# A change to a kernel

A Trainium2 kernel in raw Bass. Each change is traced through the code before it is run; then its result is given, and at the end why.

## The inputs

From the reference program:

~~~python
kernel_name = 'mk_vit_tower_postln_d1_tok_img1024_r4_00a3bc'
~~~

The reference program's inputs, by name, type and shape:

~~~text
x: float32 [64, 3, 96, 96]
L0_tok_W: float32 [256, 768]
L0_tok_b: float32 [256]
L0_tok_cls_token: float32 [1, 1, 256]
L0_tok_pos_embed: float32 [1, 37, 256]
L0_attn_Wq: float32 [256, 1024]
L0_attn_Wkv: float32 [256, 2048]
L0_attn_Wout: float32 [1024, 256]
L0_attn_b_out: float32 [256]
L0_attn_pos_emb: float32 [64, 64]
L0_ffn_router_w: float32 [256, 8]
L0_ffn_gate_w: float32 [8, 256, 256]
L0_ffn_up_w: float32 [8, 256, 256]
L0_ffn_down_w: float32 [8, 256, 256]
L0_ffn_shared_gate_w: float32 [256, 512]
L0_ffn_shared_up_w: float32 [256, 512]
L0_ffn_shared_down_w: float32 [512, 256]
~~~

## The kernel

This version passes the check below. Parts that the changes do not touch are left out, as marked.

~~~python
from contextlib import ExitStack
import concourse.bass as bass
from concourse import mybir
ALU = mybir.AluOpType
ACT = mybir.ActivationFunctionType
F32 = mybir.dt.float32
I16 = mybir.dt.int16
I32 = mybir.dt.int32
U32 = mybir.dt.uint32
AX_X = mybir.AxisListType.X
def vit_tower(nc, x, tok_w, tok_b, cls_token, pos_embed, wq, wkv, wout, b_out, cope_emb,
              router_w, gate_w, up_w, down_w, sh_gate_w, sh_up_w, sh_down_w, out):
    P = 128
    IMGS, CH, SIDE, _ = x.shape
    EMB, PD = tok_w.shape
# ... lines 16 to 18 left out
    KE = EMB // P
# ... lines 20 to 24 left out
    NEXP, _, FF = gate_w.shape
    SH = sh_gate_w.shape[1] // FF
    TOPK = 2
    TPG = 3
    ROWS = TPG * TOK
    G = -(-IMGS // TPG)
# ... lines 31 to 35 left out
    SCALE = float(DH) ** -0.5
    RNE = 12582912.0
    EPS = 1e-5
    SHIFTS = [32, 16, 8, 4, 2]
    REC = EMB + TOPK
    TOKENS = G * ROWS
    CAP = -(-G * ROWS // P) * P
    NT = (TOPK * G * ROWS - NEXP) // P + NEXP
    SLOTS = NEXP * CAP + NT * P
    assert NT % 4 == 2 and NEXP == 8 and SLOTS % P == 0 and G % 4 == 2
    assert TOK + 1 < 64 and FF == 256 and EMB == 256 and ROWS <= P
    with ExitStack() as ctx:
        def sb(name, shape, dt=F32):
            return ctx.enter_context(nc.sbuf_tensor(name, shape, dt))
        def sem(name):
            return ctx.enter_context(nc.semaphore(name))
        tokT = sb("tokT", [P, KP, EMB])
        wq_sb = sb("wq_sb", [P, KE, INNER])
        wkv_sb = sb("wkv_sb", [P, KE, 2 * INNER])
        wout_sb = sb("wout_sb", [P, FT, EMB])
        gu_sb = sb("gu_sb", [P, NEXP, KE, 2, FF])
        down_sb = sb("down_sb", [P, NEXP, KE, EMB])
        sgu_sb = sb("sgu_sb", [P, SH, KE, 2, FF])
        sdown_sb = sb("sdown_sb", [P, SH * KE, EMB])
        rw_sb = sb("rw_sb", [P, KE, NEXP])
        bout_b = sb("bout_b", [P, EMB])
        pe_nat = sb("pe_nat", [TOK + 2, EMB])
# ... lines 63 to 70 left out
        iota8 = sb("iota8", [P, NEXP])
# ... lines 72 to 76 left out
        htok = sb("htok", [P, EMB])
# ... lines 78 to 102 left out
        res1 = sb("res1", [P, EMB])
        h1 = sb("h1", [P, EMB])
# ... lines 105 to 110 left out
        rlg = sb("rlg", [P, NEXP])
        rexp = sb("rexp", [P, NEXP])
        rsum = sb("rsum", [P, 1])
        rinv = sb("rinv", [P, 1])
        rsc = sb("rsc", [P, NEXP])
        top = sb("top", [P, 8])
        topi = sb("topi", [P, 8], U32)
        topf = sb("topf", [P, 8])
        c1 = sb("c1", [P, NEXP])
        c2 = sb("c2", [P, NEXP])
        chosen = sb("chosen", [P, NEXP])
        earlier = sb("earlier", [P, NEXP])
        slot8 = sb("slot8", [P, NEXP])
        pick = sb("pick", [P, TOPK, NEXP])
        slotf = sb("slotf", [P, TOPK])
        idf = sb("idf", [P, 1])
        ids = sb("ids", [P, TOPK], U32)
        rec = sb("rec", [P, REC])
        slotu = sb("slotu", [P, TOPK], U32)
# ... lines 130 to 134 left out
        ones = sb("ones", [P, P])
        slot0 = sb("slot0", [P, NEXP])
        no_ids = sb("no_ids", [P, SLOTS // P], U32)
        tile_no = sb("tile_no", [P, NT])
        past = sb("past", [P, NT, NEXP])
        cnt = sb("cnt", [P, 3, NEXP])
        tl = sb("tl", [P, 3, NT])
        AT_ONCE = 6
        names = sb("names", [P, NT // 4])
        tile_experts = sb("tile_experts", [P, NT // 4], I32)
        tile_slot = sb("tile_slot", [P, NT], I32)
# ... lines 146 to 150 left out
        y_sb = spare[:, 4 * P:4 * P + 2 * EMB].rearrange("p (i e) -> p i e", i=2)
        xg = attn[:].rearrange("p h b j -> p (h b j)")[:, :4 * EMB].rearrange("p (b e) -> p b e", b=4)
        NB = 4
        last_a = wkv_sb[:].rearrange("p k n -> p (k n)")
        yc = last_a[:, :2 * NB * EMB].rearrange("p (b j e) -> p b j e", b=NB, j=TOPK)
        resc = last_a[:, 2 * NB * EMB:3 * NB * EMB].rearrange("p (b e) -> p b e", b=NB)
        outc = last_a[:, 3 * NB * EMB:].rearrange("p (b e) -> p b e", b=NB)
# ... lines 158 to 162 left out
        h1_d = nc.dram_tensor("h1_d", [TOPK * TOKENS, EMB], F32, kind="Internal").ap()
        rec_d = nc.dram_tensor("rec_d", [TOKENS, REC], F32, kind="Internal").ap()
        ids_d = nc.dram_tensor("ids_d", [SLOTS, 1], U32, kind="Internal").ap()
        y_d = nc.dram_tensor("y_d", [TOPK * TOKENS, EMB], F32, kind="Internal").ap()
# ... lines 167 to 169 left out
        ps_s = ctx.enter_context(nc.psum_tensor("ps_s", [P, 512], F32))
        ps_acc = ctx.enter_context(nc.psum_tensor("ps_acc", [P, 512], F32))
# ... lines 172 to 175 left out
        w_ffn = sem("w_ffn")
# ... lines 177 to 208 left out
        proj_done = sem("proj_done")
        res1_done = sem("res1_done")
        var1 = sem("var1")
        rstd1 = sem("rstd1")
        h1_ready = sem("h1_ready")
        h1t_done = sem("h1t_done")
        h1t_sb = sem("h1t_sb")
        rout_done = sem("rout_done")
        rlg_ready = sem("rlg_ready")
        rexp_ready = sem("rexp_ready")
        gu_done = sem("gu_done")
        thg_ready = sem("thg_ready")
        hid_ready = sem("hid_ready")
        hidt_done = sem("hidt_done")
        hidt_sb = sem("hidt_sb")
        ffn_done = sem("ffn_done")
# ... lines 225 to 230 stand in the diff
        ids_stored = sem("ids_stored")
        ids_left = sem("ids_left")
        ids_zeroed = sem("ids_zeroed")
        counted = sem("counted")
        tiles_ready = sem("tiles_ready")
        ids_taken = sem("ids_taken")
        ids_kept = sem("ids_kept")
        xg_zeroed = sem("xg_zeroed")
        tile_ids = [sem(f"tile_ids_{i}") for i in range(4)]
        tile_x = [sem(f"tile_x_{i}") for i in range(4)]
        tile_xt = sem("tile_xt")
        tile_xt_sb = sem("tile_xt_sb")
        tile_gu = sem("tile_gu")
        tile_tanh = sem("tile_tanh")
        tile_hid = sem("tile_hid")
        tile_hidt = sem("tile_hidt")
        tile_hidt_sb = sem("tile_hidt_sb")
        tile_y = sem("tile_y")
        tile_y_sb = sem("tile_y_sb")
        tile_stored = [sem(f"tile_stored_{i}") for i in range(4)]
        rec_in = [sem(f"rec_in_{i}") for i in range(NB)]
        res2_done = sem("res2_done")
        var2 = sem("var2")
        rstd2 = sem("rstd2")
        out_ready = sem("out_ready")
        stored = [sem(f"stored_{i}") for i in range(NB)]
        dve_tab = sem("dve_tab")
        dve_tile = sem("dve_tile")
        dve_last = sem("dve_last")
        dve_attn = sem("dve_attn")
        dve_soft = sem("dve_soft")
# ... lines 262 to 268 stand in the diff
            return isinstance(g, int) and g == 0
        x_rows = x.rearrange("b c (r i) w -> (b c r) (i w)", i=PATCH)
        out_rows = out.rearrange("b t e -> (b t) e")
        def split(t, a0, a1):
            return t[:ROWS, :, a0:a1].rearrange("p (k h) a -> p k h a", h=4)
        def halves(t, a0, a1):
            return t[:ROWS, :, a0:a1].rearrange("p (k h) a -> p k h a", h=HB)
        def apart(eng):
            eng.nop(nofuse=True)
        block = ctx.enter_context(nc.Block())
        @block.sync
        def _(sp):
            def load_x(g, row):
                if not first(g):
                    sp.wait_ge(xp_ready, g)
                sp.dma_start(x_sb[:, :], x_rows[bass.ds(row, XR), :]).then_inc(x_in, 16)
            def store_rows(g, row):
# ... lines 286 to 291 stand in the diff
            load_x(0, 0)
            sp.dma_start(pe_nat[:TOK, :], pos_embed[0]).then_inc(w_small, 16)
            sp.dma_start(pe_nat[TOK:TOK + 1, :], tok_b.rearrange("(a e) -> a e", a=1)).then_inc(w_small, 16)
            sp.dma_start(pe_nat[TOK + 1:, :], cls_token[0]).then_inc(w_small, 16)
            for h in range(2):
                sp.dma_start(cope_nat[DH * h:DH * h + DH, :], cope_emb).then_inc(w_small, 16)
            sp.dma_start(wq_sb[:, :, :], wq.rearrange("(t p) n -> p t n", p=P)).then_inc(w_q, 16)
            sp.dma_start(wkv_sb[:, :, :], wkv.rearrange("(t p) n -> p t n", p=P)).then_inc(w_kv, 16)
            sp.dma_start(wout_sb[:, :, :], wout.rearrange("(t p) n -> p t n", p=P)).then_inc(w_o, 16)
            load_x(1, XR)
            sp.dma_start(bout_b[:, :], b_out.partition_broadcast(P)).then_inc(w_o, 16)
            sp.dma_start(rw_sb[:, :, :], router_w.rearrange("(t p) e -> p t e", p=P)).then_inc(w_ffn, 16)
            for t in range(KE):
                rows = slice(P * t, P * t + P)
                for j, w in enumerate((sh_gate_w, sh_up_w)):
                    sp.dma_start(sgu_sb[:, :, t, j, :], w[rows, :].rearrange("p (s f) -> p s f", f=FF)
                                 ).then_inc(w_ffn, 16)
                for j, w in enumerate((gate_w, up_w)):
                    sp.dma_start(gu_sb[:, :, t, j, :], w[:, rows, :].rearrange("e p f -> p e f")
                                 ).then_inc(w_ffn, 16)
                sp.dma_start(down_sb[:, :, t, :], down_w[:, rows, :].rearrange("e p n -> p e n")
                             ).then_inc(w_ffn, 16)
            sp.dma_start(sdown_sb[:, :, :], sh_down_w.rearrange("(t p) n -> p t n", p=P)).then_inc(w_ffn, 16)
            sp.wait_ge(consts, N_CONSTS)
            sp.dma_start(ids_d.rearrange("(p n) o -> p (n o)", p=P), no_ids[:, :]).then_inc(ids_zeroed, 16)
# ... lines 317 to 325 stand in the diff
            sp.wait_ge(tiles_ready, 1)
# ... lines 327 to 332 stand in the diff
                    sp.wait_ge(ids_taken, t + 1)
                    load_ids(t + 4, b)
            for t in range(NT - 6, NT - 4):
                sp.wait_ge(ids_taken, t + 1)
                load_ids(t + 4, t % 4)
            by_token = y_d.rearrange("(j n) e -> n j e", j=TOPK)
            def load_rec(g, row, b):
                sp.dma_start(recc[:ROWS, b], rec_d[bass.ds(row, ROWS), :]).then_inc(rec_in[b], 16)
                sp.dma_start(yc[:ROWS, b], by_token[bass.ds(row, ROWS)]).then_inc(rec_in[b], 16)
            sp.wait_ge(rec_stored, 16 * G + 1)
            for b in range(4):
                sp.wait_ge(tile_stored[b], 16 * -(-(NT - b) // 4))
            for g in range(NB):
                load_rec(g, g * ROWS, g)
            with sp.Fori(1, G // NB) as four:
                for b in range(NB):
# ... lines 349 to 355 left out
            sp.wait_ge(h1_stored, 16 * TOPK * G)
        N_W_FFN = 16 * (2 + 5 * KE)
        @block.gpsimd
        def _(pool):
# ... lines 360 to 365 left out
            nc.gpsimd.iota(iota8[:], pattern=[[1, NEXP]], base=0, channel_multiplier=0,
                           allow_small_or_imprecise_dtypes=True).then_inc(consts, 1)
            nc.gpsimd.memset(ones[:], 1.0).then_inc(consts, 1)
            nc.gpsimd.memset(earlier_than[:], 1.0).then_inc(consts, 1)
            nc.gpsimd.memset(earlier[:], 0.0).then_inc(consts, 1)
            nc.gpsimd.memset(no_ids[:], TOPK * TOKENS).then_inc(consts, 1)
            for table, pattern, row in ((slot0, [[CAP, NEXP]], 0), (tile_no, [[1, NT]], 0), (idf, [[0, 1]], 1)):
                nc.gpsimd.iota(table[:], pattern=pattern, base=0, channel_multiplier=row,
# ... lines 374 to 377 left out
            nc.gpsimd.affine_select(out=same_img[:], in_=same_img[:], compare_op=ALU.is_ge, fill=0.0, base=0,
# ... lines 379 to 383 left out
            nc.gpsimd.affine_select(out=same_img[:], in_=same_img[:], compare_op=ALU.is_ge, fill=0.0,
                                    base=TOK - 1, pattern=[[TOK, TPG], [0, TOK]],
                                    channel_multiplier=-1).then_inc(consts, 1)
            def regroup(g):
                pool.wait_ge(x_in, g * 16 + 16)
                if not first(g):
                    pool.wait_ge(xt_done, g * 2)
                apart(pool)
                nc.gpsimd.tensor_copy(xp_sb[:, :, :].rearrange("p r (i w) -> p r i w", w=PATCH),
                                      x_sb[:, :].rearrange("p (i r w) -> p r i w", r=NPH, w=PATCH)
                                      ).then_inc(xp_ready, 1)
            def stage1(g):
                pool.wait_ge(ht_sb, g + 1)
                if first(g):
                    pool.wait_ge(w_o, 32)
                nc.gpsimd.tensor_tensor(htok[:ROWS], htok[:ROWS], bout_b[:ROWS], ALU.add).then_inc(htok_ready, 1)
            def norm(g, var, ve, rs, rstd):
# ... lines 401 to 407 stand in the diff
                        ids_d[:, :], bass.IndirectOffsetOnAxis(ap=slotu[:ROWS, j:j + 1], axis=0),
                        ids[:ROWS, j:j + 1], None).then_inc(ids_stored, 16)
            def numbers_left(f):
                if not first(f):
                    pool.wait_ge(ids_stored, f * 16 * TOPK)
                apart(pool)
                pool.nop().then_inc(ids_left, 1)
            regroup(0)
            regroup(1)
            stage1(0)
            pool.wait_ge(ids_zeroed, 16)
            def middle(t):
                if not isinstance(t, int) or t < G - 1:
                    regroup(t + 1)
                norm(t - 1, var1, ve1, rs1, rstd1)
                stage1(t)
# ... lines 424 to 432 left out
            LAST_ID = TOPK * TOKENS - 1
# ... lines 434 to 455 left out
            pool.wait_ge(h1_stored, 16 * TOPK * G)
# ... lines 457 to 469 left out
            with pool.Fori(1, NT // 4 - 1) as four:
# ... lines 471 to 473 left out
            for t in range(NT - 6, NT):
                if t + 2 < NT:
                    keep_ids(t + 2, (t + 2) // 4, (t + 2) % 4)
                scatter_y(t, t % 4)
            def norm_last(pair):
                pool.wait_ge(var2, pair + 1)
                of = bass.ds(pair * 2, 2)
                nc.gpsimd.tensor_tensor(rsc2[:ROWS, of], vec[:ROWS, of], neg_half[:ROWS].to_broadcast([ROWS, 2]),
# ... lines 482 to 485 left out
        def _(pe):
            def patches(g):
                if not first(g):
                    pe.wait_ge(v_ready, g * 2 - 1)
                if not isinstance(g, int) or g > 1:
# ... lines 491 to 493 left out
                for half, bank in enumerate([ps_s, ps_acc]):
# ... lines 495 to 531 left out
            def v_part(g, s):
                if s == 0 and not first(g):
                    pe.wait_ge(sum_read, g)
# ... lines 535 to 557 left out
            def attend(g, ahead):
# ... lines 559 to 574 left out
                            mm = nc.tensor.matmul(ps_e[odd * DH:odd * DH + DH, half,
                                                       f % 4 * ROWS:(f % 4 + 1) * ROWS],
                                                  v_sb[:ROWS, h * DH:h * DH + DH], attnT[:ROWS, h],
                                                  start=True, stop=True)
                    mm.then_inc(o_done, 1)
                if first(g):
                    pe.wait_ge(w_o, 32)
                for f in range(FT):
                    if f % 4 == 0:
                        pe.wait_ge(ot_sb, g * 2 + f // 4 + 1)
                    mm = nc.tensor.matmul(ps_s[:ROWS, :EMB], oT[:, f], wout_sb[:, f, :],
                                          start=(f == 0), stop=(f == FT - 1))
                mm.then_inc(proj_done, 1)
            def ffn(f, after, ahead):
                pe.wait_ge(v_ready, after * 2 + 2)
                pe.wait_ge(h1t_sb, f + 1)
                for k in range(KE):
# ... lines 592 to 597 stand in the diff
                        mm = nc.tensor.matmul(ps_g[:ROWS, (i + 1) % 2], h1T[:, k], sgu_sb[:, i, k],
                                              start=(k == 0), stop=(k == KE - 1))
# ... lines 600 to 605 stand in the diff
                    pe.wait_ge(hid_ready, f * NFF + i + 1)
                    for k in range(KE):
                        mm = nc.tensor.transpose([ps_t[:, 0], ps_s][i][:, k * ROWS:(k + 1) * ROWS],
                                                 hid[:ROWS, i % 2, k * P:(k + 1) * P], ident[:ROWS, :ROWS])
                    mm.then_inc(hidt_done, 1)
                    if ahead is not None and i == NFF - 1:
                        qk(ahead, 1)
                for i in range(NFF):
                    pe.wait_ge(hidt_sb, f * NFF + i + 1)
                    if i == 0:
                        pe.wait_ge(sum_read, f + 1)
                    for k in range(KE):
                        mm = nc.tensor.matmul(ps_acc[:ROWS, :EMB], hidT[:, i % 2, k, :ROWS], sdown_sb[:, i * KE + k],
                                              start=(i == 0 and k == 0), stop=(i == NFF - 1 and k == KE - 1))
                mm.then_inc(ffn_done, 1)
# ... lines 621 to 626 stand in the diff
                nc.tensor.matmul(ps_s[:ROWS, EMB:EMB + NEXP], ones[:ROWS, :ROWS], earlier[:ROWS],
                                 start=False, stop=True).then_inc(rank_done, 1)
            pe.wait_ge(w_tok, 16)
            pe.wait_ge(consts, N_CONSTS)
            for s, bank in enumerate([ps_g[:, 0], ps_g[:, 1], ps_t[:, 0]]):
                for j in range(2):
                    for m in range(KE):
                        mm = nc.tensor.transpose(bank[:, j * EMB + m * P:j * EMB + m * P + P],
                                                 w_nat[:, m, (2 * s + j) * P:(2 * s + j + 1) * P], ident[:])
                mm.then_inc(setup_t, 1)
            pe.wait_ge(w_small, 80)
            for m in range(KE):
                mm = nc.tensor.transpose(ps_t[:, 1, m * (TOK + 2):(m + 1) * (TOK + 2)],
                                         pe_nat[:, m * P:(m + 1) * P], ident[:TOK + 2, :TOK + 2])
            mm.then_inc(setup_t, 1)
            pe.wait_ge(setup_sb, 3)
            pe.wait_ge(tables, 8)
            pe.wait_ge(zeroed, 3)
            def before(t, ahead):
                score(t)
                v_part(t, 0)
                if not first(t):
                    attend(t - 1, t)
                cope_tables(t)
                if ahead is not None:
                    patches(ahead)
                if first(t):
                    pe.wait_ge(sim_sb, 2)
                v_part(t, 1)
                h_by_tokens(t)
                if not first(t):
                    normed(t - 1)
                if ahead is not None:
                    embed(ahead)
            patches(0)
            embed(0)
# ... lines 663 to 672 stand in the diff
            ffn(G - 3, G - 2, G - 1)
            before(G - 1, None)
            ffn(G - 2, G - 1, None)
# ... lines 676 to 684 stand in the diff
                for k in range(KE):
                    mm = nc.tensor.transpose(x_banks[b % 2][:, k * P:(k + 1) * P], xg[:, b, k * P:(k + 1) * P],
                                             ident[:])
                mm.then_inc(tile_xt, 1)
            def experts(four):
                named = nc.tensor.value_load(tile_experts[0:1, bass.ds(four, 1)], min_val=0,
                                             max_val=NEXP ** AT_ONCE - 1)
                of = []
                for n in range(AT_ONCE):
                    of.append(nc.tensor.snap(named >> (3 * n) & (NEXP - 1)))
                return of
            def gate_up_tile(t, i, e):
                pe.wait_ge(tile_xt_sb, t + 1)
                for k in range(KE):
                    mm = nc.tensor.matmul(ps_g[:, i], xgT[:, i, k],
                                          gu_sb[:, bass.ds(e, 1), k].rearrange("p o j f -> p (o j f)"),
                                          start=(k == 0), stop=(k == KE - 1))
                mm.then_inc(tile_gu, 1)
            def tile(turn, b, ahead, e, e_ahead):
                t, i = turn * 4 + b, b % 2
                pe.wait_ge(tile_hid, t + 1)
                for k in range(KE):
                    mm = nc.tensor.transpose(ps_t[:, i, k * P:(k + 1) * P], hid[:, i, k * P:(k + 1) * P], ident[:])
                mm.then_inc(tile_hidt, 1)
                if ahead >= 3:
                    transpose_x(t + 3, turn + (b + 3) // 4, (b + 3) % 4)
                if ahead >= 2:
                    gate_up_tile(t + 2, i, e_ahead)
                pe.wait_ge(tile_hidt_sb, t + 1)
                for k in range(KE):
                    mm = nc.tensor.matmul(ps_e[:, i, :EMB], hidT[:, i, k],
                                          down_sb[:, bass.ds(e, 1), k].rearrange("p o f -> p (o f)"),
                                          start=(k == 0), stop=(k == KE - 1))
                mm.then_inc(tile_y, 1)
            pe.wait_ge(tiles_ready, 1)
            transpose_x(0, 0, 0)
            transpose_x(1, 0, 1)
            of = experts(0)
            gate_up_tile(0, 0, of[0])
            transpose_x(2, 0, 2)
            gate_up_tile(1, 1, of[1])
            with pe.Fori(0, NT // 4 - 1) as four:
                of = experts(four)
                for b in range(4):
                    tile(four, b, 3, of[b], of[b + 2])
            of = experts(NT // 4 - 1) + [None, None]
            for n in range(6):
                t = NT - 6 + n
                tile(t // 4, t % 4, min(3, NT - 1 - t), of[n], of[n + 2])
        @block.scalar
        def _(act):
            def embed(g):
                for half, bank in enumerate([ps_s, ps_acc]):
                    act.wait_ge(xt_done, g * 2 + half + 1)
                    nc.scalar.copy(patT[:, half], bank[:, :NPH * XR].rearrange("p (c n) -> p c n", n=XR)
                                   ).then_inc(xt_sb, 1)
# ... lines 741 to 766 left out
            def h_by_tokens(g):
# ... lines 768 to 770 left out
                nc.scalar.copy(htok[:ROWS], ps_t[:ROWS, 1, :EMB]).then_inc(ht_sb, 1)
# ... lines 772 to 783 left out
            def spread(g):
                act.wait_ge(weights, g + 1)
                nc.scalar.copy(attn[:ROWS], lg[:ROWS].unsqueeze(2).to_broadcast([ROWS, HEADS, TPG, TOK])
                               ).then_inc(attn_ready, 1)
            def ffn(f, ahead):
# ... lines 789 to 799 left out
                for i in range(NFF):
                    act.wait_ge(hidt_done, f * NFF + i + 1)
                    nc.scalar.copy(hidT[:, i % 2, :, :ROWS],
                                   [ps_t[:, 0], ps_s][i][:, :KE * ROWS].rearrange("p (k r) -> p k r", k=KE)
# ... lines 804 to 846 left out
            x_banks = [ps_s, ps_acc]
            def x_in_sbuf(t, i):
                act.wait_ge(tile_xt, t + 1)
                nc.scalar.copy(xgT[:, i], x_banks[i][:, :EMB].rearrange("p (k r) -> p k r", k=KE)
# ... lines 851 to 854 left out
            def tile(t, i, ahead):
                act.wait_ge(tile_hidt, t + 1)
                nc.scalar.copy(hidT[:, i], ps_t[:, i, :EMB].rearrange("p (k r) -> p k r", k=KE)
# ... lines 858 to 868 left out
            with act.Fori(0, NT // 2 - 2) as pair:
                for i in range(2):
                    tile(pair * 2 + i, i, 3)
            for t in range(NT - 4, NT):
                tile(t, t % 2, min(3, NT - 1 - t))
            def store(g, row, b, lo):
                act.wait_ge(out_ready, g + 1)
                n = (ROWS - lo) // 16 * 16
                act.dma_start(out_rows[bass.ds(row, n), :], outc[lo:lo + n, b]).then_inc(stored[b], 16)
                act.dma_start(out_rows[bass.ds(row + n, ROWS - lo - n), :], outc[lo + n:ROWS, b]
# ... lines 879 to 889 left out
        def _(dve):
            class Steps:
                def __init__(self, sem, per):
                    self.sem, self.per, self.n = sem, per, 0
                def did(self, ins):
                    ins.then_inc(self.sem, 1)
                    self.n += 1
                def settle(self, g):
                    dve.wait_ge(self.sem, g * self.per + self.n)
                def end(self):
                    assert self.n == self.per, (self.n, self.per)
                    self.n = 0
            A = Steps(dve_attn, DVE_ATTN)
            S = Steps(dve_soft, DVE_SOFT)
            F = Steps(dve_ffn, DVE_FFN)
            V = nc.vector
            def embed(g):
                dve.wait_ge(emb_done, g + 1)
                for m in range(KE):
                    src = ps_t[:, 0, m * NPAT:(m + 1) * NPAT].rearrange("p (c b r) -> p c b r", c=NPH, b=TPG)
                    dst = hT[:, m, :, 1:].rearrange("p b (r c) -> p c b r", c=NPH)
                    pos = posb[:, m, 1:].rearrange("p (r c) -> p c r", c=NPH).unsqueeze(2).to_broadcast(
                        [P, NPH, TPG, NPH])
                    V.tensor_tensor(dst, src, pos, ALU.add).then_inc(hT_ready, 1)
# ... lines 914 to 916 left out
            def scores(g):
                for s, banks in enumerate([ps_g, ps_t]):
# ... lines 919 to 921 left out
                    for b in range(1, TPG):
                        apart(dve)
                        own = own_img[:ROWS, b:b + 1].unsqueeze(2).unsqueeze(3).to_broadcast([ROWS, 2, 4, TOK])
# ... lines 925 to 930 left out
            def cope(g, part):
                if part == 0:
                    dve.wait_ge(tanh_sb, g + 1)
                    A.did(V.tensor_scalar(gate[:ROWS, :, 1:1 + TOK], th[:ROWS], -0.5, 0.5, ALU.mult, ALU.add))
                if part == 1:
                    A.settle(g)
                    A.did(V.tensor_tensor_scan(flat(u)[:, ::-1], flat(scan_keep)[:, ::-1], flat(gate)[:, ::-1],
                                               0.0, ALU.mult, ALU.add))
                if part == 2:
                    A.settle(g)
                    A.did(V.tensor_scalar(flat(rr), flat(u), RNE, -RNE, ALU.add, ALU.add))
# ... lines 942 to 944 left out
                    A.did(V.tensor_tensor(flat(dI), flat(rr), flat(up), ALU.add))
                if part == 3:
# ... lines 947 to 953 left out
                    A.did(V.tensor_tensor(flat(q), flat(u), flat(dE), ALU.subtract))
# ... lines 955 to 970 left out
                if part == 6:
                    centre = table[:, :, :, 1:1 + TOK]
                    A.settle(g)
                    A.did(V.tensor_tensor(halves(nb, 0, TOK), halves(nb, 0, TOK), centre, ALU.subtract))
                    A.settle(g)
                    A.did(V.tensor_tensor(nb[:ROWS], q[:ROWS, :, 1:1 + TOK], nb[:ROWS], ALU.mult))
                    A.settle(g)
                    A.did(V.tensor_tensor(halves(nb, 0, TOK), halves(nb, 0, TOK), centre, ALU.add))
                if part == 7:
                    A.settle(g)
                    A.did(V.scalar_tensor_tensor(nb[:ROWS], simS[:ROWS], SCALE, nb[:ROWS], ALU.mult, ALU.add))
                    A.settle(g)
                    A.did(V.tensor_reduce(mx[:ROWS], nb[:ROWS], AX_X, ALU.max))
                    A.settle(g)
                    V.tensor_tensor(lg[:ROWS], nb[:ROWS], mx[:ROWS].unsqueeze(2).to_broadcast([ROWS, HEADS, TOK]),
                                    ALU.subtract).then_inc(logits, 1)
                    A.end()
            def attention(g):
                keep = same_img[:ROWS].rearrange("p b j -> p (b j)").unsqueeze(1).to_broadcast([ROWS, 4, ROWS])
                for s in range(4):
                    bank = (ps_g[:, s] if s < 2 else ps_t[:, s - 2])
                    dve.wait_ge(at_done, g * 4 + s + 1)
                    V.tensor_tensor(attnT[:ROWS, 4 * s:4 * s + 4],
                                    bank[:ROWS, :4 * ROWS].rearrange("p (h r) -> p h r", h=4), keep, ALU.mult
                                    ).then_inc(at_sb, 1)
            def softmax_norm(g):
                dve.wait_ge(exp_ready, g + 1)
                S.did(V.tensor_reduce(den[:ROWS], ex[:ROWS], AX_X, ALU.add))
# ... lines 999 to 1001 left out
                V.tensor_tensor(lg[:ROWS], ex[:ROWS], rden[:ROWS].unsqueeze(2).to_broadcast([ROWS, HEADS, TOK]),
                                ALU.mult).then_inc(weights, 1)
            def norm1(g):
                dve.wait_ge(proj_done, g + 1)
                dve.wait_ge(htok_ready, g + 1)
                V.tensor_tensor(res1[:ROWS], ps_s[:ROWS, :EMB], htok[:ROWS], ALU.add).then_inc(res1_done, 1)
# ... lines 1008 to 1013 left out
                V.tensor_scalar(ve1[:ROWS], mv1[:ROWS, 1:2], EPS, None, ALU.add).then_inc(var1, 1)
                if not first(g):
                    dve.wait_ge(h1_stored, g * 16 * TOPK)
                    dve.wait_ge(h1t_done, g)
                dve.wait_ge(rstd1, g + 1)
                V.tensor_scalar(h1[:ROWS], res1[:ROWS], mv1[:ROWS, 0:1], rs1[:ROWS], ALU.subtract, ALU.mult
                                ).then_inc(h1_ready, 1)
                S.end()
            def router(f, part):
                if part == 0:
                    dve.wait_ge(rout_done, f + 1)
                    F.did(V.tensor_reduce(rmax[:ROWS], ps_s[:ROWS, :NEXP], AX_X, ALU.max))
                    F.settle(f)
                    V.tensor_scalar(rlg[:ROWS], ps_s[:ROWS, :NEXP], rmax[:ROWS], None, ALU.subtract
                                    ).then_inc(rlg_ready, 1)
                if part == 1:
                    dve.wait_ge(rexp_ready, f + 1)
                    F.did(V.reciprocal(rinv[:ROWS], rsum[:ROWS]))
                    F.settle(f)
                    F.did(V.tensor_scalar(rsc[:ROWS], rexp[:ROWS], rinv[:ROWS], None, ALU.mult))
                    F.settle(f)
                    apart(dve)
                    F.did(V.max(top[:ROWS], rsc[:ROWS]))
                    F.settle(f)
                    apart(dve)
                    F.did(V.max_index(topi[:ROWS], top[:ROWS], rsc[:ROWS]))
                    F.settle(f)
                    F.did(V.tensor_copy(topf[:ROWS], topi[:ROWS]))
                    F.settle(f)
                    F.did(V.tensor_scalar(c1[:ROWS], iota8[:ROWS], topf[:ROWS, 0:1], None, ALU.is_equal))
                    F.did(V.tensor_scalar(c2[:ROWS], iota8[:ROWS], topf[:ROWS, 1:2], None, ALU.is_equal))
                    F.settle(f)
# ... lines 1046 to 1056 stand in the diff
                F.did(V.tensor_copy(ids[:ROWS, 0:1], idf[:ROWS]))
                F.did(V.tensor_scalar(ids[:ROWS, 1:2], idf[:ROWS], float(TOKENS), None, ALU.add))
                F.settle(f)
                F.did(V.tensor_tensor(pick[:ROWS, 0], c1[:ROWS], slot8[:ROWS], ALU.mult))
                F.did(V.tensor_tensor(pick[:ROWS, 1], c2[:ROWS], slot8[:ROWS], ALU.mult))
                F.did(V.tensor_scalar(idf[:ROWS], idf[:ROWS], float(ROWS), None, ALU.add))
# ... lines 1063 to 1070 stand in the diff
                F.did(V.scalar_tensor_tensor(sg[:ROWS, i % 2], thg[:ROWS, i % 2], 1.0, bank[:, :FF],
                                             ALU.add, ALU.mult))
# ... lines 1073 to 1079 stand in the diff
                router(f, 0)
                hidden(f, 0)
                router(f, 1)
                hidden(f, 1)
                part(6)
# ... lines 1085 to 1090 stand in the diff
                cope(t, 0)
                attention(t - 1)
                for part in range(1, 4):
                    cope(t, part)
                norm1(t - 1)
                cope(t, 4)
                cope(t, 5)
            for free in (sum_read, rec_stored):
                dve.nop().then_inc(free, 1)
            dve.wait_ge(setup_t, 4)
            dve.wait_ge(zeroed, 3)
            V.tensor_copy(posT[:], ps_t[:, 1, :KE * (TOK + 2)].rearrange("p (m t) -> p m t", m=KE)
                          ).then_inc(tables, 1)
            dve.wait_ge(tables, 1)
            for m in range(KE):
                V.tensor_scalar(posb[:, m, 1:], posT[:, m, 1:TOK], posT[:, m, TOK:TOK + 1], None, ALU.add
                                ).then_inc(tables, 1)
                V.tensor_tensor(hT[:, m, :, 0:1], posT[:, m, 0:1].unsqueeze(1).to_broadcast([P, TPG, 1]),
                                posT[:, m, TOK + 1:].unsqueeze(1).to_broadcast([P, TPG, 1]), ALU.add
# ... lines 1110 to 1116 left out
            embed(0)
            scores(0)
            for part in range(6):
                cope(0, part)
            embed(1)
            for part in range(6, 8):
                cope(0, part)
            middle(1)
            embed(2)
            with dve.Fori(2, G - 1) as t:
                ffn(t - 2, t - 1)
                middle(t)
                embed(t + 1)
            ffn(G - 3, G - 2)
            middle(G - 1)
            ffn(G - 2, G - 1)
            softmax_norm(G - 1)
# ... lines 1134 to 1175 stand in the diff
                                       ).then_inc(dve_tile, 1)
                dve.wait_ge(dve_tile, t + 1)
                V.scalar_tensor_tensor(hid[:, i], sg[:, i], 0.5, ps_g[:, i, FF:], ALU.mult, ALU.mult
                                       ).then_inc(tile_hid, 1)
            def y_tile(t, turn, b):
                if turn is not None:
                    dve.wait_ge(tile_stored[(b + 2) % 4], turn * 16)
                dve.wait_ge(tile_y, t + 1)
                V.tensor_copy(y_sb[:, b % 2], ps_e[:, b % 2, :EMB]).then_inc(tile_y_sb, 1)
            hidden_tile(0, 0)
            for t in range(4):
                hidden_tile(t + 1, (t + 1) % 2)
                y_tile(t, 1 if t >= 2 else None, t)
            with dve.Fori(1, NT // 4) as four:
                for b in range(4):
                    hidden_tile(four * 4 + b + 1, (b + 1) % 2)
                    y_tile(four * 4 + b, four + b // 2, b)
            hidden_tile(NT - 1, 1)
            y_tile(NT - 2, NT // 4, 0)
            y_tile(NT - 1, NT // 4, 1)
            L = Steps(dve_last, 8)
            def norm2(pair, turn, b, n):
# ... lines 1198 to 1201 left out
                V.tensor_scalar(outc[:ROWS, b + n], resc[:ROWS, b + n], mvc[:ROWS, b + n, 0:1],
                                rsc2[:ROWS, bass.ds(pair * 2 + n, 1)], ALU.subtract, ALU.mult).then_inc(out_ready, 1)
            def last_pass(pair, turn, b, before):
                for c in (b, b + 1):
                    dve.wait_ge(rec_in[c], (turn + 1) * 16 * 2)
                    L.did(V.scalar_tensor_tensor(resc[:ROWS, c], yc[:ROWS, c, 0], recc[:ROWS, c, EMB:EMB + 1],
                                                 recc[:ROWS, c, :EMB], ALU.mult, ALU.add))
# ... lines 1209 to 1211 left out
                for c in (b, b + 1):
                    L.did(V.scalar_tensor_tensor(resc[:ROWS, c], yc[:ROWS, c, 1], recc[:ROWS, c, EMB + 1:EMB + 2],
                                                 resc[:ROWS, c], ALU.mult, ALU.add))
# ... lines 1215 to 1225 left out
                V.tensor_scalar(vec[:ROWS, bass.ds(pair * 2, 2)], mvc[:ROWS, b:b + 2, 1], EPS, None, ALU.add
                                ).then_inc(var2, 1)
                L.end()
# ... lines 1229 to 1235 left out
            last = G // 2 - 1
            last_pass(last, G // NB, 0, (last - 1, G // NB - 1, 2))
            for n in range(2):
                norm2(last, G // NB, 0, n)
# ... lines 1240 to 1261 left out
~~~

## The check

Each version is built for the chip and then run in the instruction-level simulator with its race detector on. The run must end, and the outputs must be finite and agree with the reference within bounds. A version can fail by a data race, a semaphore race, a deadlock, NaN or inf, wrong values, a read of memory that it has not written, or a refusal by the build. The simulator fills memory that was never written with NaN and refuses most reads of bytes that still belong to an earlier tile.

## Change 1, to the kernel above

~~~diff
--- before.py
+++ after.py
@@ -225,6 +225,7 @@
         chosen_ready = sem("chosen_ready")
         rank_done = sem("rank_done")
         sum_read = sem("sum_read")
+        slots_ready = sem("slots_ready")
         rec_ready = sem("rec_ready")
         h1_stored = sem("h1_stored")
         rec_stored = sem("rec_stored")
@@ -262,7 +263,7 @@
         dve_ffn = sem("dve_ffn")
         DVE_ATTN = 24
         DVE_SOFT = 4
-        DVE_FFN = 19
+        DVE_FFN = 18
         NFF = SH
         N_CONSTS = 17
         def first(g):
@@ -286,6 +287,7 @@
                 sp.wait_ge(h1_ready, g + 1)
                 for j in range(TOPK):
                     sp.dma_start(h1_d[bass.ds(row + j * TOKENS, ROWS), :], h1[:ROWS]).then_inc(h1_stored, 16)
+            def store_rec(g, row):
                 sp.wait_ge(rec_ready, g + 1)
                 sp.dma_start(rec_d[bass.ds(row, ROWS), :], rec[:ROWS]).then_inc(rec_stored, 16)
             sp.dma_start(w_nat[:, :, :], tok_w.rearrange("(t p) d -> p t d", p=P)).then_inc(w_tok, 16)
@@ -317,9 +319,12 @@
             with sp.Fori(2, G - 1) as t:
                 load_x(t, t * XR)
                 store_rows(t - 2, (t - 2) * ROWS)
+                store_rec(t - 2, (t - 2) * ROWS)
             load_x(G - 1, (IMGS - TPG) * CH * NPH)
             for g in range(G - 3, G):
                 store_rows(g, g * ROWS)
+                if g < G - 1:
+                    store_rec(g, g * ROWS)
             def load_ids(t, b):
                 slot = nc.sync.value_load(tile_slot[0:1, bass.ds(t, 1)], min_val=0, max_val=SLOTS - P)
                 sp.dma_start(ids_in[:, b:b + 1], ids_d[bass.ds(slot, P), :]).then_inc(tile_ids[b], 16)
@@ -327,6 +332,7 @@
             sp.wait_ge(ids_stored, 16 * TOPK * G)
             for t in range(4):
                 load_ids(t, t)
+            store_rec(G - 1, (G - 1) * ROWS)
             with sp.Fori(0, NT // 4 - 1) as four:
                 for b in range(4):
                     t = four * 4 + b
@@ -401,7 +407,7 @@
                 pool.wait_ge(var, g + 1)
                 nc.gpsimd.tensor_tensor(rs[:ROWS], ve[:ROWS], neg_half[:ROWS], ALU.pow).then_inc(rstd, 1)
             def scatter(f):
-                pool.wait_ge(rec_ready, f + 1)
+                pool.wait_ge(slots_ready, f + 1)
                 apart(pool)
                 for j in range(TOPK):
                     nc.gpsimd.indirect_dma_start(
@@ -592,6 +598,7 @@
                     mm = nc.tensor.matmul(ps_s[:ROWS, :NEXP], h1T[:, k], rw_sb[:, k, :],
                                           start=(k == 0), stop=(k == KE - 1))
                 mm.then_inc(rout_done, 1)
+                last = isinstance(f, int) and f == G - 1
                 pe.wait_ge(ht_sb, after + 1)
                 def gate_up(i):
                     for k in range(KE):
@@ -600,6 +607,9 @@
                     mm.then_inc(gu_done, 1)
                 gate_up(0)
                 gate_up(1)
+                if last:
+                    rank(f)
+                    count()
                 if ahead is not None:
                     qk(ahead, 0)
                 for i in range(NFF):
@@ -621,6 +631,13 @@
                 if ahead is not None:
                     qk(ahead, 2)
                     qk(ahead, 3)
+                if not last:
+                    rank(f)
+            def count():
+                pe.wait_ge(slots_ready, G)
+                nc.tensor.matmul(ps_s[:, EMB:EMB + NEXP], ones[:ROWS, :], earlier[:ROWS], start=True, stop=True
+                                 ).then_inc(counted, 1)
+            def rank(f):
                 pe.wait_ge(chosen_ready, f + 1)
                 nc.tensor.matmul(ps_s[:ROWS, EMB:EMB + NEXP], earlier_than[:ROWS, :ROWS], chosen[:ROWS],
                                  start=True, stop=False)
@@ -663,10 +680,10 @@
             for part in range(4):
                 qk(0, part)
             before(0, 1)
-            pe.wait_ge(w_ffn, N_W_FFN)
             for part in range(4):
                 qk(1, part)
             before(1, 2)
+            pe.wait_ge(w_ffn, N_W_FFN)
             with pe.Fori(2, G - 1) as t:
                 ffn(t - 2, t - 1, t)
                 before(t, t + 1)
@@ -676,9 +693,6 @@
             attend(G - 1, None)
             normed(G - 1)
             ffn(G - 1, G - 1, None)
-            pe.wait_ge(rec_ready, G)
-            nc.tensor.matmul(ps_s[:, EMB:EMB + NEXP], ones[:ROWS, :], earlier[:ROWS], start=True, stop=True
-                             ).then_inc(counted, 1)
             x_banks = [ps_s, ps_acc]
             def transpose_x(t, turn, b):
                 pe.wait_ge(tile_x[b], turn * 16 + 16)
@@ -1046,11 +1060,12 @@
                     V.tensor_tensor(chosen[:ROWS], c1[:ROWS], c2[:ROWS], ALU.add).then_inc(chosen_ready, 1)
             def hidden_sum(f):
                 dve.wait_ge(rec_stored, f * 16 + 1)
-                dve.wait_ge(ids_left, f + 1)
                 dve.wait_ge(ffn_done, f + 1)
                 V.tensor_tensor(rec[:ROWS, :EMB], ps_acc[:ROWS, :EMB], h1[:ROWS], ALU.add).then_inc(sum_read, 1)
-                F.did(V.tensor_copy(rec[:ROWS, EMB:EMB + TOPK], top[:ROWS, :TOPK]))
+                dve.wait_ge(sum_read, f + 2)
+                V.tensor_copy(rec[:ROWS, EMB:EMB + TOPK], top[:ROWS, :TOPK]).then_inc(rec_ready, 1)
             def slots(f):
+                dve.wait_ge(ids_left, f + 1)
                 dve.wait_ge(rank_done, f + 1)
                 F.did(V.tensor_tensor(slot8[:ROWS], ps_s[:ROWS, EMB:EMB + NEXP], slot0[:ROWS], ALU.add))
                 F.did(V.tensor_tensor(earlier[:ROWS], earlier[:ROWS], chosen[:ROWS], ALU.add))
@@ -1063,8 +1078,7 @@
                 F.settle(f)
                 F.did(V.tensor_reduce(slotf[:ROWS], pick[:ROWS], AX_X, ALU.add))
                 F.settle(f)
-                V.tensor_copy(slotu[:ROWS], slotf[:ROWS]).then_inc(rec_ready, 1)
-                F.end()
+                V.tensor_copy(slotu[:ROWS], slotf[:ROWS]).then_inc(slots_ready, 1)
             def hidden(f, i):
                 bank = ps_g[:ROWS, (i + 1) % 2]
                 dve.wait_ge(thg_ready, f * NFF + i + 1)
@@ -1073,7 +1087,54 @@
                 F.settle(f)
                 V.scalar_tensor_tensor(hid[:ROWS, i % 2], sg[:ROWS, i % 2], 0.5, bank[:, FF:],
                                        ALU.mult, ALU.mult).then_inc(hid_ready, 1)
+            def tiles():
+                W = Steps(dve_tab, 0)
+                dve.wait_ge(counted, 1)
+                tiles_of, through, one8 = cnt[:, 0], cnt[:, 1], cnt[:, 2]
+                W.did(V.tensor_scalar(tiles_of, ps_s[:, EMB:EMB + NEXP], (P - 1) / 2, 1.0 / P, ALU.add, ALU.mult))
+                W.did(V.memset(one8, 1.0))
+                W.settle(0)
+                W.did(V.tensor_scalar(tiles_of, tiles_of, RNE, -RNE, ALU.add, ALU.add))
+                W.settle(0)
+                W.did(V.tensor_tensor_scan(through, one8, tiles_of, 0.0, ALU.mult, ALU.add))
+                W.settle(0)
+                by_tile = [P, NT, NEXP]
+                W.did(V.tensor_tensor(past[:], tile_no[:].unsqueeze(2).to_broadcast(by_tile),
+                                      through.unsqueeze(1).to_broadcast(by_tile), ALU.is_ge))
+                W.settle(0)
+                W.did(V.tensor_reduce(tl[:, 0], past[:], AX_X, ALU.add))
+                W.settle(0)
+                W.did(V.tensor_tensor(past[:], past[:], tiles_of.unsqueeze(1).to_broadcast(by_tile), ALU.mult))
+                W.settle(0)
+                W.did(V.tensor_reduce(tl[:, 1], past[:], AX_X, ALU.add))
+                W.settle(0)
+                W.did(V.tensor_tensor(tl[:, 1], tile_no[:], tl[:, 1], ALU.subtract))
+                W.did(V.tensor_scalar(tl[:, 2], tl[:, 0], float(CAP), None, ALU.mult))
+                W.settle(0)
+                W.did(V.scalar_tensor_tensor(tl[:, 2], tl[:, 1], float(P), tl[:, 2], ALU.mult, ALU.add))
+                W.did(V.tensor_scalar(tl[:, 0], tl[:, 0], float(NEXP - 1), None, ALU.min))
+                W.settle(0)
+                W.did(V.tensor_copy(tile_slot[:], tl[:, 2]))
+                of_place = [tl[:, 0, n:n + NT - AT_ONCE + 1:4] for n in range(AT_ONCE)]
+                W.did(V.tensor_copy(names[:], of_place[-1]))
+                for n in range(AT_ONCE - 2, -1, -1):
+                    W.settle(0)
+                    W.did(V.scalar_tensor_tensor(names[:], names[:], float(NEXP), of_place[n], ALU.mult, ALU.add))
+                W.settle(0)
+                W.did(V.tensor_copy(tile_experts[:], names[:]))
+                W.settle(0)
+                V.nop().then_inc(tiles_ready, 1)
             def ffn(f, g):
+                if isinstance(f, int) and f == G - 1:
+                    router(f, 0)
+                    router(f, 1)
+                    slots(f)
+                    tiles()
+                    hidden(f, 0)
+                    hidden(f, 1)
+                    hidden_sum(f)
+                    F.end()
+                    return
                 def part(n):
                     if g is not None:
                         cope(g, n)
@@ -1085,6 +1146,7 @@
                 hidden_sum(f)
                 part(7)
                 slots(f)
+                F.end()
             def middle(t):
                 softmax_norm(t - 1)
                 scores(t)
@@ -1134,42 +1196,6 @@
             attention(G - 1)
             norm1(G - 1)
             ffn(G - 1, None)
-            W = Steps(dve_tab, 0)
-            dve.wait_ge(counted, 1)
-            tiles_of, through, one8 = cnt[:, 0], cnt[:, 1], cnt[:, 2]
-            W.did(V.tensor_scalar(tiles_of, ps_s[:, EMB:EMB + NEXP], (P - 1) / 2, 1.0 / P, ALU.add, ALU.mult))
-            W.did(V.memset(one8, 1.0))
-            W.settle(0)
-            W.did(V.tensor_scalar(tiles_of, tiles_of, RNE, -RNE, ALU.add, ALU.add))
-            W.settle(0)
-            W.did(V.tensor_tensor_scan(through, one8, tiles_of, 0.0, ALU.mult, ALU.add))
-            W.settle(0)
-            by_tile = [P, NT, NEXP]
-            W.did(V.tensor_tensor(past[:], tile_no[:].unsqueeze(2).to_broadcast(by_tile),
-                                  through.unsqueeze(1).to_broadcast(by_tile), ALU.is_ge))
-            W.settle(0)
-            W.did(V.tensor_reduce(tl[:, 0], past[:], AX_X, ALU.add))
-            W.settle(0)
-            W.did(V.tensor_tensor(past[:], past[:], tiles_of.unsqueeze(1).to_broadcast(by_tile), ALU.mult))
-            W.settle(0)
-            W.did(V.tensor_reduce(tl[:, 1], past[:], AX_X, ALU.add))
-            W.settle(0)
-            W.did(V.tensor_tensor(tl[:, 1], tile_no[:], tl[:, 1], ALU.subtract))
-            W.did(V.tensor_scalar(tl[:, 2], tl[:, 0], float(CAP), None, ALU.mult))
-            W.settle(0)
-            W.did(V.scalar_tensor_tensor(tl[:, 2], tl[:, 1], float(P), tl[:, 2], ALU.mult, ALU.add))
-            W.did(V.tensor_scalar(tl[:, 0], tl[:, 0], float(NEXP - 1), None, ALU.min))
-            W.settle(0)
-            W.did(V.tensor_copy(tile_slot[:], tl[:, 2]))
-            of_place = [tl[:, 0, n:n + NT - AT_ONCE + 1:4] for n in range(AT_ONCE)]
-            W.did(V.tensor_copy(names[:], of_place[-1]))
-            for n in range(AT_ONCE - 2, -1, -1):
-                W.settle(0)
-                W.did(V.scalar_tensor_tensor(names[:], names[:], float(NEXP), of_place[n], ALU.mult, ALU.add))
-            W.settle(0)
-            W.did(V.tensor_copy(tile_experts[:], names[:]))
-            W.settle(0)
-            V.nop().then_inc(tiles_ready, 1)
             def hidden_tile(t, i):
                 dve.wait_ge(tile_tanh, t + 1)
                 V.scalar_tensor_tensor(sg[:, i], thg[:, i], 1.0, ps_g[:, i, :FF], ALU.add, ALU.mult
~~~

### Trace

1. Hunks in order.
 - New semaphore `slots_ready`.
 - `DVE_FFN` goes from 19 to 18.
 - SP: `store_rec` is split from `store_rows`, and `store_rec(G - 1, ...)` moves behind the first four `load_ids`.
 - Pool: `scatter` waits on `slots_ready`.
 - PE: `rank` and `count` become functions. On the last group they run right after `gate_up(1)`, in `ps_s[:, EMB:EMB+NEXP]`.
 - PE: the `w_ffn` wait moves behind `before(1, 2)`, and the tail `pe.wait_ge(rec_ready, G)` with its count matmul goes.
 - DVE: `rec_ready` moves to the copy into `rec`, `ids_left` moves to `slots`, and `slotu` increments `slots_ready`.
 - DVE: the table code becomes `tiles()`, and the last `ffn` runs router, slots, tiles, hidden, hidden_sum.

2. Does 18 match the number of `F.did` calls? Router part 0 has one (`rmax`). Part 1 has `rinv`, `rsc`, `top`, `topi`, `topf`, `c1`, `c2`, which is seven. `slots` has `slot8`, `earlier`, two `ids`, two `pick`, `idf`, `slotf`, which is eight. Two `hidden` calls give two. 1+7+8+2 = 18. In the last group n is 8 after the router, 16 after slots, 17 and 18 after the hidden calls. `F.end()` holds in both orders.

3. Is `rec` complete when SP stores it? The first write increments `sum_read`, and then `dve.wait_ge(sum_read, f + 2)` stands before the copy. The start-up nop gives 1, so f=0 reaches 2 after its sum and f=G-1 reaches G+1. `rec_ready` therefore implies both writes. Overwriting `rec` still waits on `rec_stored, f * 16 + 1`, and stores arrive in group order: t-2 in the loop, then G-3, G-2, and G-1 last. The final `sp.wait_ge(rec_stored, 16 * G + 1)` follows that last store. SP is consistent.

4. Are `ids` and `slotu` protected? Both are written only in `slots`, now behind `dve.wait_ge(ids_left, f + 1)`, which Pool gives after `ids_stored` reaches f*32. `scatter` reads them after `slots_ready` f+1. The last `F.settle` before `slotu` covers the `ids` writes. For group 0, `ids_left` comes from a nop without a wait of its own.

5. Can the last group deadlock? PE gives `rout_done`, then `gate_up(0)` and `gate_up(1)`, then waits `chosen_ready` G. DVE gives `chosen` after `rexp_ready`. The ACT lines of `ffn` are partly left out, but both its gate/up inputs (`gu_done`) and `rlg_ready` are already produced without DVE's `hidden`. Then `rank_done`, `slots`, `slots_ready` G, `count`, `counted`, `tiles`, and only then `hidden(f, 0)`, for which PE waits with `hid_ready`. No cycle shows in the printed lines.

6. Is bank `ps_s` shared safely in that stretch? `rank` writes it after `chosen_ready`, so the router logits have been read. `count` writes all 128 partitions after `slots_ready` G, so the read into `slot8` is finished, and `earlier` has been settled. `tiles` reads the counts. The next write to `ps_s` is the transpose of i=1, which waits for `hid_ready` of G*NFF. `hidden(f, 1)` comes after `tiles()` on DVE, behind `W.settle` waits. This bank is ordered.

7. Is the later `w_ffn` wait early enough? `before(1, 2)` calls attend, normed, patches and so on. The weights counted by `w_ffn` (`rw_sb`, `sgu_sb`, `sdown_sb`, `gu_sb`, `down_sb`) are used by `ffn` and the tiles in the printed lines, and the wait stands before the first `ffn`. `normed` is left out in part, but its printed place feeds `h1t_done` only. Nothing is found here.

8. What did the removed `pe.wait_ge(rec_ready, G)` order besides the count? In the old code `rec_ready` came from `slotu`, after `hidden_sum` on DVE. PE therefore entered the tile phase only after DVE had read `ps_acc` in `V.tensor_tensor(rec[:ROWS, :EMB], ps_acc[:ROWS, :EMB], h1[:ROWS], ALU.add)`. Now PE's last acts in the shared FFN are the matmuls into `ps_acc[:ROWS, :EMB]` and `mm.then_inc(ffn_done, 1)`. Only then can DVE's `dve.wait_ge(ffn_done, f + 1)` pass and the read start.

9. What does PE do next? It runs `pe.wait_ge(tiles_ready, 1)`, `transpose_x(0, 0, 0)` and `transpose_x(1, 0, 1)`. With `x_banks = [ps_s, ps_acc]`, b=1 takes `ps_acc`, and its transposes write columns 0 to 255 on all partitions: the very columns `hidden_sum` reads. `tiles_ready` was incremented at the end of `tiles()`, before both `hidden` calls and before `hidden_sum`. It says nothing about that read. `transpose_x` holds one wait, `pe.wait_ge(tile_x[b], turn * 16 + 16)`.

10. Does `tile_x[1]` at 16 imply the read by another route? The gathered rows need `tile_ids[1]`, from `load_ids(1, 1)`. SP issues that after `tiles_ready` and `ids_stored` of 16*TOPK*G. `ids_stored` follows `scatter(G - 1)`, which follows `slots_ready`, which DVE gives before `tiles()`. Pool's printed `h1_stored` wait follows `norm1`, which is earlier still. `store_rec(G - 1)`, which would carry `rec_ready`, stands behind the four `load_ids`, so it does not gate them. The Pool gather code is partly left out, and no printed line there waits on `sum_read` or `rec_ready`.

11. Does PE meet a later DVE signal itself? Between `ffn_done` and `transpose_x(1)` it has none: `gate_up_tile(0, 0)` comes after it and waits on ACT's `tile_xt_sb`. The waits on `sum_read` printed in PE are `v_part` and `pe.wait_ge(sum_read, f + 1)` in `ffn`. With f=G-1 the latter needs G, which is met by group G-2's read. The value G+1 is waited on by no PE line printed. DVE may thus still read `ps_acc` while PE writes it. The Trainium skill's PSUM page states that a TensorE write and a VectorE read in one bank and quadrant are not arbitrated but raise an error, so an explicit semaphore is required.

12. Other moved reads. `ps_g` is rewritten by `gate_up_tile` only after PE has passed `hid_ready` for both parts. `ps_s` is rewritten by `transpose_x(0)` after `hidt_sb` covers ACT's copy. `ps_t` and `hid` in the tile phase sit behind `tile_hid`, which DVE gives after `hidden_sum`. `top` is read once more before the next router writes it, on the same in-order DVE queue with several `F.settle` waits between. Only `ps_acc` is open.

13. Weighing. Counts, protocol and `ps_s` use come out consistent. The removed wait was also the guard of the last shared sum in `ps_acc`, and the early `tiles_ready` plus the delayed `store_rec` take away the alternative routes. An unordered PE write against a DVE read of one PSUM bank is the forecast, flagged even where the gather happens to be slow. The remaining doubt is an unprinted Pool wait.

Verdict before the run: it fails with a data race (chance of passing: 20 in 100).

### Result

The version failed with a data race.

~~~text
PsumBankConflict: PSUM bank conflict (core 0): PE WRITE(ps_acc) and the earlier DVE READ(ps_acc) both use PSUM bank 7, partitions 0-31, and nothing orders them: the earlier instruction is DVE instruction #1567 and engine PE is only synchronized with DVE instructions through #1566.
Prior Instruction I-3225 : DVE TensorTensor wait:S[ffn_done]>=22 out=[dt.float32@rec_set:[[258, 111], [1, 256]]] in=[dt.float32@ps_acc_set:[[512, 111], [1, 256]], dt.float32@h1_set:[[256, 111], [1, 256]]] op=AluOpType.add  update:S[sum_read]++1
Current Instruction I-1614 :  PE Matmult wait:S[tile_x_1]>=16 out=[dt.float32@ps_acc_set:[[512, 128], [1, 128]]] in=[dt.float32@ident_set:[[128, 128], [1, 128]], dt.float32@attn_set+256:[[1776, 128], [1, 128]]] start_tensor_calc=True stop_tensor_calc=True is_transpose=True tile_size=(128, 128) tile_position=(0, 0) 
~~~

## Trying a fix

Steps 9 to 11 name this fault. With G = 22, `ffn_done` at 22 admits DVE #1567, the final `hidden_sum` read of `ps_acc`. PE, synchronized through #1566, writes bank 7 after only `tile_x_1` reaches 16. It needs `sum_read` at G + 1 = 23 before `transpose_x(1, 0, 1)`.

~~~diff
--- before.py
+++ after.py
@@ -733,4 +733,5 @@
             pe.wait_ge(tiles_ready, 1)
             transpose_x(0, 0, 0)
+            pe.wait_ge(sum_read, G + 1)
             transpose_x(1, 0, 1)
             of = experts(0)
~~~

The start-up nop and G group sums bring `sum_read` to exactly G + 1, so the new wait covers the last read. That read needs `ffn_done`, already given by PE, and earlier record stores, so no cycle appears. Later `ps_acc` transposes follow in PE order. Counts and memory are unchanged. The early table still bypasses the old barrier, and a left-out alias or wait in the tile phase could expose another race. Chance of passing: 86 in 100.

The patched version passed the check.

The pass confirms that PE's wait for `sum_read` at G + 1 orders the last read of `ps_acc` before the first tile-phase write there; the patched version was not run on a chip. The patch cures the fault and keeps the early tables, the late `store_rec` and the first transposes into `ps_s`. It gives up only the overlap of the second tile's transposes, and the PE work queued behind them, with that last sum.

## Why change 1 failed

The deciding rule is that a signal covers only the work in front of it: `tiles_ready`, now given before `hidden_sum`, says nothing of the last add. Before the change `pe.wait_ge(rec_ready, G)` protected these lines, because `rec_ready` came with `slotu`, behind that add.

The Trainium skill's PSUM page says the chip does not arbitrate a TensorE write against a VectorE read in one bank and quadrant: overlap raises an error and spoils the read. A chip would be harmed when they overlap, and also when the transposes write these columns before the add reads them, since the add then takes the wrong values; whether and how often either happens was not measured.

The trace in hindsight. The forecast was right. Steps 8 to 11 decided it, and they hold. Step 10 rested on partly unprinted Pool gather code, and the message settles that doubt: no route through `tile_x` orders the read. Step 7 is wrong to call `normed` left out in part: no line of its body is printed, so what it reads and signals is not shown. Step 5 rested on left-out ACT lines and step 7 on the left-out body of `normed`; the patched version keeps both of those reorderings, so neither brings a failure under this check. The counts recompute: 1+7+8+2 = 18 for `DVE_FFN`, and `sum_read` ends at G+1.

To carry over. When a change moves the increment that releases a phase ahead of other work, or drops a wait, list every access, in PSUM or SBUF, that the old order also covered, and check that the first conflicting access in the new phase is still ordered after it, by its own increment or by any later one that implies it is complete.
